# A change to a kernel

A Trainium2 kernel in raw Bass. Each change is traced through the code before it is run; then its result is given, and at the end why.

## The inputs

From the reference program:

~~~python
kernel_name = 'mk_conv_seq_d1_conv_nchw128_1a1f66'
_drawn_inputs = setup_inputs
def setup_inputs(seed: int = 0):
    np.random.seed(seed)
    _w = jnp.asarray
    def _rec_inputs():
        import jax
        import jax.numpy as jnp
        _gk = jax.random.key(seed)
        x = -0.0003957 + 1 * jax.random.normal(jax.random.fold_in(_gk, 1), (32, 128, 56, 56), jnp.float32)
        return x
    x = _rec_inputs()
    def _L0_conv_setup():
        import jax, jax.numpy as jnp
        import numpy as np
        POOL_K = 8
        THRESH = 0.05
        EPS = 1e-05
        def _round_ste(x):
            return x + jax.lax.stop_gradient(jnp.round(x) - x)
        def _quant_act_uint(x, scale, bits):
            n = 2.0 ** bits - 1.0
            return jnp.clip(_round_ste(x / scale), 0.0, n) * scale
        def _quant_weight_per_oc(w, bits):
            n = 2.0 ** (bits - 1) - 1.0
            s = jnp.max(jnp.abs(w), axis=(1, 2, 3), keepdims=True) / n
            return jnp.clip(_round_ste(w / s), -n, n) * s
        def _conv(x, w):
            return jax.lax.conv_general_dilated(x, w, window_strides=(1, 1), padding=((1, 1), (1, 1)), dimension_numbers=('NCHW', 'OIHW', 'NCHW'))
        def _predictor_mask(x):
            B, C, H, W = x.shape
            pooled = x.reshape(B, C, H // POOL_K, POOL_K, W // POOL_K, POOL_K).mean(axis=(3, 5))
            m = pooled >= THRESH
            m = jnp.repeat(jnp.repeat(m, POOL_K, axis=2), POOL_K, axis=3)
            return jax.lax.stop_gradient(m)
        key = jax.random.key(seed)
        k1, k2, k3 = jax.random.split(key, 3)
        x = jax.random.normal(k1, (32, 128, 56, 56), jnp.float32)
        w_high = jax.random.normal(k2, (128, 128, 3, 3), jnp.float32) * 0.05
        w_low = jax.random.normal(k3, (128, 128, 3, 3), jnp.float32) * 0.05
        return {'x': x, 'w_high': w_high, 'w_low': w_low, 'act_scale_high': jnp.float32(0.02), 'act_scale_low': jnp.float32(0.04)}
    _L0_conv_all = _L0_conv_setup()
    _L0_conv_in = {k: v for k, v in _L0_conv_all.items() if k in ('w_high', 'w_low', 'act_scale_high', 'act_scale_low', )}
    del _L0_conv_all
    return {
        "x": x,
        "L0_conv_w_high": _L0_conv_in["w_high"],
        "L0_conv_w_low": _L0_conv_in["w_low"],
        "L0_conv_act_scale_high": _L0_conv_in["act_scale_high"],
        "L0_conv_act_scale_low": _L0_conv_in["act_scale_low"],
    }
def setup_inputs(seed=0):
    import zlib
    import numpy as np
    out = dict(_drawn_inputs(seed))
    spreads = {}
    factors = {}
    for name, (base, spread) in spreads.items():
        noise = np.random.default_rng([zlib.crc32(name.encode()), seed]).standard_normal(out[name].shape)
        drawn = base * np.exp(spread * noise) if base else spread * noise
        out[name] = jnp.asarray(drawn.astype(out[name].dtype))
    for name, factor in factors.items():
        out[name] = (out[name] * factor).astype(out[name].dtype)
    return out
~~~

## The kernel

This version passes the check below.

~~~python
from contextlib import ExitStack
import concourse.bass as bass
from concourse import mybir
ALU = mybir.AluOpType
ACT = mybir.ActivationFunctionType
AX = mybir.AxisListType
F32 = mybir.dt.float32
F16 = mybir.dt.float16
I16 = mybir.dt.int16
U8 = mybir.dt.uint8
POOL = 8
THRESH = 0.05
EPS = 1e-5
TAPS = 9
BITS = {"h": (8, 8), "l": (4, 4)}
def conv_program(nc, x, w_high, w_low, scale_high, scale_low, y):
    B, C, H, W = x.shape
    OC = w_high.shape[0]
    P = 128
    assert C == P and OC == P and H == 56 and W % POOL == 0 and B % 2 == 0 and B >= 6
    BY, BX = H // POOL, W // POOL
    HW = H * W
    ROWS = POOL
    N = ROWS * W
    assert N <= 512
    PITCH = W + 2
    PLANE = (H + 2) * PITCH + 4
    PAIRS = 4
    BANDS = (("direct", 16), ("winograd", 0), ("direct", 40), ("winograd", 24), ("direct", 48))
    WINO = [row for kind, row in BANDS if kind == "winograd"]
    NW = len(WINO)
    WSTEP = (WINO[1] - WINO[0]) * PITCH
    UNITS = [(row, j) for kind, row in BANDS for j in ((None,) if kind == "direct" else range(4))]
    NU = len(UNITS)
    FIRST_STORE = 24
    FIRST_APPLY = 4
    POOL_PARTS = ((0, 1), (1, 2), (2, 3), (3, BY))
    HALVED = BY - 3
    EXTRA = 2 * 3
    MATS = TAPS + EXTRA
    BORDERS = 4 * 6
    xd = x.rearrange("b c h w -> b c (h w)")
    yd = y.rearrange("b c h w -> b c (h w)")
    with ExitStack() as ctx:
        def sb(name, shape, dt):
            return ctx.enter_context(nc.sbuf_tensor(name, shape, dt))
        def sem(name):
            return ctx.enter_context(nc.semaphore(name))
        psum = ctx.enter_context(nc.psum_tensor("psum", [P, 2 * PAIRS, 512], F32))
        xbuf = [sb(f"xbuf{p}", [P, HW], F32) for p in range(2)]
        ybuf = [sb(f"ybuf{p}", [P, HW], F32) for p in range(2)]
        rounded = {k: sb(f"rounded_{k}", [P, HW], t) for k, t in (("h", U8), ("l", I16))}
        clipped = {k: sb(f"clipped_{k}", [P, HW], F16) for k in "hl"}
        plane = {k: [sb(f"plane_{k}{p}", [P, PLANE], F16) for p in range(2)] for k in "hl"}
        v03 = {k: [sb(f"v03_{k}{p}", [P, NW, (2 * ROWS + 1) * PITCH + 4], F16) for p in range(2)] for k in "hl"}
        v1 = {k: [sb(f"v1_{k}{p}", [P, NW, ROWS * PITCH + 4], F16) for p in range(2)] for k in "hl"}
        v2 = {k: [sb(f"v2_{k}{p}", [P, NW, ROWS * PITCH + 4], F16) for p in range(2)] for k in "hl"}
        half_sum = sb("half_sum", [P, HALVED, POOL // 2 * W], F32)
        pooled = sb("pooled", [P, BY * BX], F32)
        chosen = {k: sb(f"chosen_{k}", [P, BY * BX], F16) for k in "hl"}
        mask = {k: sb(f"mask_{k}", [P, BY, W], F16) for k in "hl"}
        parts = [sb(f"parts{w}", [P, 4, N], F32) for w in range(NW)]
        sums = [sb(f"sums{w}", [P, 2, N], F32) for w in range(NW)]
        PART_AT = (0, 2, 3, 1)
        wraw = {k: sb(f"wraw_{k}", [P, C, TAPS], F32) for k in "hl"}
        wint = {k: sb(f"wint_{k}", [P, C, TAPS], I16) for k in "hl"}
        wq = {k: sb(f"wq_{k}", [P, MATS, C], F16) for k in "hl"}
        g02 = {k: sb(f"g02_{k}", [P, 3, C], F16) for k in "hl"}
        half_g1 = {k: sb(f"half_g1_{k}", [P, 3, C], F16) for k in "hl"}
        wT = {k: sb(f"wT_{k}", [P, MATS, OC], F16) for k in "hl"}
        ident = sb("ident", [P, P], F16)
        zero = sb("zero", [P, 1], F16)
        act_scale = {k: sb(f"act_scale_{k}", [P, 1], F32) for k in "hl"}
        inv_act = {k: sb(f"inv_act_{k}", [P, 1], F32) for k in "hl"}
        eps_int = {k: sb(f"eps_int_{k}", [P, 1], I16) for k in "hl"}
        q_eps = {k: sb(f"q_eps_{k}", [P, 1], F32) for k in "hl"}
        neg_q_eps = {k: sb(f"neg_q_eps_{k}", [P, 1], F32) for k in "hl"}
        w_max = {k: sb(f"w_max_{k}", [P, 1], F32) for k in "hl"}
        w_scale = {k: sb(f"w_scale_{k}", [P, 1], F32) for k in "hl"}
        w_inv = {k: sb(f"w_inv_{k}", [P, 1], F32) for k in "hl"}
        w_sum = {k: sb(f"w_sum_{k}", [P, 1], F32) for k in "hl"}
        out_scale = {k: sb(f"out_scale_{k}", [P, 1], F32) for k in "hl"}
        neg_out_scale = {k: sb(f"neg_out_scale_{k}", [P, 1], F32) for k in "hl"}
        bias_part = {k: sb(f"bias_part_{k}", [P, 1], F32) for k in "hl"}
        bias = sb("bias", [P, 1], F32)
        s_scales = sem("scales_loaded")
        s_w = {k: sem(f"w_loaded_{k}") for k in "hl"}
        s_ident = sem("ident_ready")
        s_chain = sem("setup_chain")
        s_act = sem("act_scales_ready")
        s_border = sem("borders_ready")
        s_out_scales = sem("out_scales_ready")
        s_wq = {k: sem(f"wq_ready_{k}") for k in "hl"}
        s_wt = {k: sem(f"w_transposed_{k}") for k in "hl"}
        s_wT = {k: sem(f"wT_ready_{k}") for k in "hl"}
        s_x = [sem(f"x_loaded{p}") for p in range(2)]
        s_half = sem("half_sums_ready")
        s_pooled = sem("x_pooled")
        s_chosen = sem("blocks_chosen")
        s_mask = sem("masks_ready")
        s_round = {k: sem(f"rounded_ready_{k}") for k in "hl"}
        s_clip = {k: sem(f"clipped_ready_{k}") for k in "hl"}
        s_plane = {k: sem(f"plane_ready_{k}") for k in "hl"}
        s_v = {k: sem(f"v_ready_{k}") for k in "hl"}
        s_high = sem("high_product")
        s_low = sem("low_product")
        s_part = sem("high_scaled")
        s_both = sem("both_scaled")
        s_sums = sem("sums_ready")
        s_merged = sem("band_merged")
        s_stored = [sem(f"y_stored{p}") for p in range(2)]
        block = ctx.enter_context(nc.Block())
        def rows(buf, at, count, step=1):
            return buf[:, at:at + count * step * PITCH].rearrange("p (h s w) -> p h s w", s=step, w=PITCH)[:, :, 0, 0:W]
        def moving(k, p, row, j, t):
            if j is None:
                return rows(plane[k][p], (row + t // 3) * PITCH + 1 + t % 3, ROWS)
            w = WINO.index(row)
            if j in (1, 2):
                return rows((v1, v2)[j - 1][k][p][:, w, :], 1 + t, ROWS)
            return rows(v03[k][p][:, w, :], (j // 3) * PITCH + 1 + t, ROWS, 2)
        def stationary(k, j, t):
            if j is None:
                return wT[k][:, t, :]
            return wT[k][:, {0: 0, 1: TAPS, 2: TAPS + 3, 3: 6}[j] + t, :]
        def first_image(n):
            return isinstance(n, int) and n == 0
        def early(n):
            return isinstance(n, int) and n < 2
        def loaded(i):
            return 16 * i + 16
        def over_images(eng, body):
            body(0, 0, 2)
            body(0, 1, 2)
            with eng.Fori(1, B // 2 - 1) as i:
                body(i, 0, 2)
                body(i, 1, 2)
            body(B // 2 - 1, 0, 1)
            body(B // 2 - 1, 1, 0)
        @block.sync
        def _(sp):
            for k, scale in (("h", scale_high), ("l", scale_low)):
                sp.dma_start(act_scale[k][:, :], scale.to_broadcast([P, 1])).then_inc(s_scales, 16)
            sp.dma_start(wraw["h"][:, :, :].rearrange("p c t -> p (c t)"),
                         w_high.rearrange("o c a b -> o (c a b)")).then_inc(s_w["h"], 16)
            sp.dma_start(xbuf[0][:, :], xd[0, :, :]).then_inc(s_x[0], 16)
            sp.dma_start(wraw["l"][:, :, :].rearrange("p c t -> p (c t)"),
                         w_low.rearrange("o c a b -> o (c a b)")).then_inc(s_w["l"], 16)
            sp.dma_start(xbuf[1][:, :], xd[1, :, :]).then_inc(s_x[1], 16)
            def load(i, p):
                n = 2 * (i - 1) + p
                sp.wait_ge(s_pooled, held(i, len(POOL_PARTS) * (n + 1)))
                sp.wait_ge(s_round["l"], held(i, 2 * n + 2))
                sp.wait_ge(s_round["h"], held(i, 2 * n + 2))
                sp.dma_start(xbuf[p][:, :], xd[bass.ds(2 * i + p, 1), :, :].rearrange("b c n -> (b c) n")
                             ).then_inc(s_x[p], 16)
            def held(i, value):
                return value if isinstance(i, int) else sp.snap(value)
            def step(i, p, ahead, last=False):
                n = 2 * i + p
                cut = FIRST_STORE * W
                all_units, all_bands = held(i, n * NU + NU), held(i, n * NW + NW)
                sp.wait_ge(s_merged, n * NW + 1)
                sp.dma_start(yd[bass.ds(n, 1), :, 0:cut].rearrange("b c n -> (b c) n"),
                             ybuf[p][:, 0:cut]).then_inc(s_stored[p], 16)
                if ahead:
                    load(i + 1 + p, 1 - p)
                sp.wait_ge(s_merged, all_bands)
                if not last:
                    sp.wait_ge(s_both, all_units)
                    sp.dma_start(yd[bass.ds(n, 1), :, cut:HW].rearrange("b c n -> (b c) n"),
                                 ybuf[p][:, cut:HW]).then_inc(s_stored[p], 16)
                else:
                    tail = BANDS[-1][1] * W
                    sp.dma_start(yd[n, :, cut:tail], ybuf[p][:, cut:tail]).then_inc(s_stored[p], 16)
                    sp.wait_ge(s_both, all_units)
                    sp.dma_start(yd[n, :, tail:HW], ybuf[p][:, tail:HW]).then_inc(s_stored[p], 16)
            load(1, 0)
            with sp.Fori(0, B // 2 - 2) as i:
                step(i, 0, True)
                step(i, 1, True)
            step(B // 2 - 2, 0, True)
            step(B // 2 - 2, 1, False)
            step(B // 2 - 1, 0, False)
            step(B // 2 - 1, 1, False, last=True)
            sp.wait_ge(s_stored[0], 32 * (B // 2))
            sp.wait_ge(s_stored[1], 32 * (B // 2) + 16)
        @block.gpsimd
        def _(pool):
            nc.gpsimd.memset(zero[:, :], 0.0).then_inc(s_ident, 1)
            nc.gpsimd.memset(ident[:, :], 0.0).then_inc(s_ident, 1)
            pool.wait_ge(s_ident, 2)
            nc.gpsimd.affine_select(out=ident[:, :], in_=ident[:, :], compare_op=ALU.not_equal, fill=1.0,
                                    base=0, pattern=[[-1, P]], channel_multiplier=1).then_inc(s_ident, 1)
            pool.wait_ge(s_act, 1)
            for k in "hl":
                for p in range(2):
                    top = plane[k][p][:, 0:PITCH + 2]
                    sides = plane[k][p][:, 2 * PITCH:(H + 1) * PITCH].rearrange("p (h w) -> p h w", w=PITCH)[:, :, 0:2]
                    bottom = plane[k][p][:, (H + 1) * PITCH:PLANE]
                    for part in (top, sides, bottom):
                        shape = list(part.shape)
                        src = zero[:, :].to_broadcast(shape) if len(shape) == 2 else \
                            zero[:, :].unsqueeze(2).to_broadcast(shape)
                        nc.gpsimd.tensor_scalar(part, src, neg_q_eps[k][:, 0:1], None, ALU.add
                                                ).then_inc(s_border, 1)
                    for buf, at in ((v03, 2 * ROWS * PITCH), (v2, ROWS * PITCH)):
                        nc.gpsimd.memset(buf[k][p][:, :, at:at + 2], 0.0).then_inc(s_border, 1)
                    closing = v1[k][p][:, :, ROWS * PITCH:ROWS * PITCH + 2]
                    nc.gpsimd.tensor_scalar(closing, zero[:, :].unsqueeze(2).to_broadcast(list(closing.shape)),
                                            neg_q_eps[k][:, 0:1], 2.0, ALU.add, ALU.mult).then_inc(s_border, 1)
            def half_sums(i, p):
                n = 2 * i + p
                pool.wait_ge(s_x[p], loaded(i))
                if not first_image(n):
                    pool.wait_ge(s_pooled, len(POOL_PARTS) * n)
                halves = xbuf[p][:, (BY - HALVED) * POOL * W:HW].rearrange("p (a y w) -> p a y w", a=HALVED, y=2)
                nc.gpsimd.tensor_tensor(half_sum[:, :, :], halves[:, :, 0, :], halves[:, :, 1, :], ALU.add
                                        ).then_inc(s_half, 1)
            def merge(n, p, w):
                last_unit = UNITS.index((WINO[w], 3))
                part = parts[w]
                pool.wait_ge(s_both, n * NU + last_unit + 1)
                if not first_image(n):
                    pool.wait_ge(s_merged, (n - 1) * NW + w + 1)
                for e, op in enumerate((ALU.add, ALU.subtract)):
                    nc.gpsimd.tensor_tensor(sums[w][:, e, :], part[:, PART_AT[1], :], part[:, PART_AT[2], :], op
                                            ).then_inc(s_sums, 1)
                pool.wait_ge(s_sums, 2 * (n * NW + w + 1))
                out = ybuf[p][:, WINO[w] * W:(WINO[w] + 2 * ROWS) * W]
                nc.gpsimd.tensor_tensor(out.rearrange("p (h e w) -> p e h w", e=2, w=W),
                                        part[:, 0:2, :].rearrange("p e (h w) -> p e h w", w=W),
                                        sums[w][:, :, :].rearrange("p e (h w) -> p e h w", w=W), ALU.add
                                        ).then_inc(s_merged, 1)
            half_sums(0, 0)
            half_sums(0, 1)
            def body(i, p, after):
                n = 2 * i + p
                if not early(n):
                    pool.wait_ge(s_stored[p], 32 * i)
                merge(n, p, 0)
                if after == 2:
                    half_sums(i + 1, p)
                merge(n, p, 1)
            over_images(pool, body)
        @block.tensor
        def _(pe):
            pe.wait_ge(s_ident, 3)
            for n, k in enumerate("hl"):
                pe.wait_ge(s_wq[k], 4)
                for t in range(MATS):
                    bank = psum[:, 2 * n + t // 8, :].bitcast(F16)
                    last = nc.tensor.transpose(bank[:, (t % 8) * OC:(t % 8 + 1) * OC], wq[k][:, t, :], ident[:, :])
                    if t == 7 or t == MATS - 1:
                        last.then_inc(s_wt[k], 1)
            for k in "hl":
                pe.wait_ge(s_wT[k], 2)
            pe.wait_ge(s_border, BORDERS)
            def body(i, p, _):
                n = 2 * i + p
                for u, (row, j) in enumerate(UNITS):
                    pair = u % PAIRS
                    back = PAIRS if u >= PAIRS else NU - max(c for c in range(NU) if c % PAIRS == pair) + u
                    if u >= PAIRS or not first_image(n):
                        pe.wait_ge(s_both, n * NU + u - back + 1)
                    for k, done in (("h", s_high), ("l", s_low)):
                        if u == 0:
                            pe.wait_ge(s_plane[k], 2 * n + 2)
                        if j == 0 and row == WINO[0]:
                            pe.wait_ge(s_v[k], 3 * n + 3)
                        count = TAPS if j is None else 3
                        for t in range(count):
                            last = nc.tensor.matmul(psum[:, 2 * pair + (k == "l"), 0:N], stationary(k, j, t),
                                                    moving(k, p, row, j, t), start=(t == 0), stop=(t == count - 1))
                        last.then_inc(done, 1)
            over_images(pe, body)
        @block.scalar
        def _(act):
            def cut(part):
                at = FIRST_APPLY * POOL * W
                return slice(0, at) if part == 0 else slice(at, HW)
            def quantise(k, i, p, part):
                n = 2 * i + p
                if part == 0:
                    act.wait_ge(s_x[p], loaded(i))
                    if not first_image(n):
                        act.wait_ge(s_clip[k], 2 * n)
                nc.scalar.activation(rounded[k][:, cut(part)], xbuf[p][:, cut(part)], ACT.Relu,
                                     scale=inv_act[k][:, 0:1]).then_inc(s_round[k], 1)
            def shift_high(n, part):
                act.wait_ge(s_round["h"], 2 * n + part + 1)
                if part == 0 and not first_image(n):
                    act.wait_ge(s_plane["h"], 2 * n)
                nc.scalar.activation(clipped["h"][:, cut(part)], rounded["h"][:, cut(part)], ACT.Identity,
                                     bias=neg_q_eps["h"][:, 0:1]).then_inc(s_clip["h"], 1)
            def masks(n):
                act.wait_ge(s_chosen, 2 * n + 2)
                for k in "hl":
                    if not first_image(n):
                        act.wait_ge(s_plane[k], 2 * n)
                    nc.scalar.copy(mask[k][:, :, :].rearrange("p a (b x) -> p (a b) x", x=POOL),
                                   chosen[k][:, :].unsqueeze(2).to_broadcast([P, BY * BX, POOL])
                                   ).then_inc(s_mask, 1)
            act.wait_ge(s_act, 1)
            for part in range(2):
                quantise("h", 0, 0, part)
            for part in range(2):
                shift_high(0, part)
            for part in range(2):
                quantise("l", 0, 0, part)
            masks(0)
            for part in range(2):
                quantise("l", 0, 1, part)
            for n, k in enumerate("hl"):
                for m, (t0, t1) in enumerate(((0, 8), (8, MATS))):
                    act.wait_ge(s_wt[k], m + 1)
                    bank = psum[:, 2 * n + m, :].bitcast(F16)
                    nc.scalar.copy(wT[k][:, t0:t1, :], bank[:, 0:(t1 - t0) * OC].rearrange("p (t o) -> p t o", o=OC)
                                   ).then_inc(s_wT[k], 1)
            act.wait_ge(s_out_scales, 1)
            def next_image(u, i, p):
                if u == 0:
                    masks(2 * i + p)
                    quantise("h", i, p, 0)
                    quantise("h", i, p, 1)
                if u == 3:
                    shift_high(2 * i + p, 0)
                if u == 5:
                    shift_high(2 * i + p, 1)
            def second_next_image(u, i, p):
                if u == 8:
                    quantise("l", i, p, 0)
                if u == 10:
                    quantise("l", i, p, 1)
            def body(i, p, after):
                n = 2 * i + p
                for u, (row, j) in enumerate(UNITS):
                    if after:
                        next_image(u, i + p, 1 - p)
                    if after == 2:
                        second_next_image(u, i + 1, p)
                    if u == 0 and not early(n):
                        act.wait_ge(s_stored[p], 32 * i)
                    if j == 0 and not first_image(n):
                        act.wait_ge(s_merged, (n - 1) * NW + WINO.index(row) + 1)
                    dst = ybuf[p][:, row * W:row * W + N] if j is None else parts[WINO.index(row)][:, PART_AT[j], :]
                    act.wait_ge(s_high, n * NU + u + 1)
                    nc.scalar.activation(dst, psum[:, 2 * (u % PAIRS), 0:N], ACT.Identity,
                                         bias=0.0 if j in (1, 2) else bias[:, 0:1],
                                         scale=(neg_out_scale if j == 3 else out_scale)["h"][:, 0:1]
                                         ).then_inc(s_part, 1)
            over_images(act, body)
        @block.vector
        def _(dve):
            chain = [0]
            def link(ins):
                chain[0] += 1
                ins.then_inc(s_chain, 1)
                dve.wait_ge(s_chain, chain[0])
            dve.wait_ge(s_scales, 32)
            for k in "hl":
                top = 2.0 ** BITS[k][0] - 1.0
                link(nc.vector.reciprocal(inv_act[k][:, :], act_scale[k][:, :]))
                link(nc.vector.tensor_scalar(eps_int[k][:, :], inv_act[k][:, :], EPS, 0.0, ALU.mult, ALU.max))
                link(nc.vector.tensor_scalar(q_eps[k][:, :], eps_int[k][:, :], top, None, ALU.min))
                last = nc.vector.tensor_scalar(neg_q_eps[k][:, :], q_eps[k][:, :], -1.0, None, ALU.mult)
                if k == "h":
                    link(last)
                else:
                    last.then_inc(s_act, 1)
            def quantise_weights(k):
                top = 2.0 ** (BITS[k][1] - 1) - 1.0
                dve.wait_ge(s_w[k], 16)
                link(nc.vector.tensor_reduce(w_max[k][:, :], wraw[k][:, :, :].rearrange("p c t -> p (c t)"), AX.X,
                                             ALU.max, apply_absolute_value=True))
                link(nc.vector.tensor_scalar(w_scale[k][:, :], w_max[k][:, :], 1.0 / top, None, ALU.mult))
                link(nc.vector.reciprocal(w_inv[k][:, :], w_scale[k][:, :]))
                link(nc.vector.tensor_scalar(wint[k][:, :, :], wraw[k][:, :, :], w_inv[k][:, 0:1], None, ALU.mult))
                nc.vector.tensor_scalar(wq[k][:, 0:TAPS, :].rearrange("p t c -> p c t"), wint[k][:, :, :], top, -top,
                                        ALU.min, ALU.max).then_inc(s_wq[k], 1)
                dve.wait_ge(s_wq[k], 1)
                nc.vector.tensor_tensor(g02[k][:, :, :], wq[k][:, 0:3, :], wq[k][:, 6:9, :], ALU.add
                                        ).then_inc(s_chain, 1)
                chain[0] += 1
                link(nc.vector.tensor_scalar(half_g1[k][:, :, :], wq[k][:, 3:6, :], 0.5, None, ALU.mult))
                for m, op in enumerate((ALU.add, ALU.subtract)):
                    at = TAPS + 3 * m
                    nc.vector.scalar_tensor_tensor(wq[k][:, at:at + 3, :], g02[k][:, :, :], 0.5, half_g1[k][:, :, :],
                                                   ALU.mult, op).then_inc(s_wq[k], 1)
                link(nc.vector.tensor_reduce(w_sum[k][:, :], wq[k][:, 0:TAPS, :].rearrange("p t c -> p (t c)"), AX.X,
                                             ALU.add))
                link(nc.vector.tensor_tensor(out_scale[k][:, :], w_scale[k][:, :], act_scale[k][:, :], ALU.mult))
                link(nc.vector.tensor_scalar(neg_out_scale[k][:, :], out_scale[k][:, :], -1.0, None, ALU.mult))
                link(nc.vector.tensor_tensor(bias_part[k][:, :], w_sum[k][:, :], q_eps[k][:, :], ALU.mult))
                nc.vector.tensor_tensor(bias_part[k][:, :], bias_part[k][:, :], out_scale[k][:, :], ALU.mult
                                        ).then_inc(s_wq[k], 1)
            def pool_image(i, p, part):
                a0, a1 = POOL_PARTS[part]
                if part == 0:
                    dve.wait_ge(s_x[p], loaded(i))
                if a1 == BY:
                    dve.wait_ge(s_half, 2 * i + p + 1)
                    blocks = half_sum[:, :, :].rearrange("p a (y b x) -> p a b y x", b=BX, x=POOL)
                else:
                    blocks = xbuf[p][:, a0 * POOL * W:a1 * POOL * W].rearrange(
                        "p (a y b x) -> p a b y x", y=POOL, b=BX, x=POOL)
                nc.vector.tensor_reduce(pooled[:, a0 * BX:a1 * BX].rearrange("p (a b) -> p a b", b=BX), blocks,
                                        AX.XY, ALU.add).then_inc(s_pooled, 1)
            def choose(n):
                dve.wait_ge(s_pooled, len(POOL_PARTS) * (n + 1))
                if not first_image(n):
                    dve.wait_ge(s_mask, 2 * n)
                for k, op in (("h", ALU.is_ge), ("l", ALU.is_lt)):
                    nc.vector.tensor_scalar(chosen[k][:, :], pooled[:, :], 1.0 / POOL ** 2, THRESH, ALU.mult, op
                                            ).then_inc(s_chosen, 1)
            def clip_low(n):
                dve.wait_ge(s_round["l"], 2 * n + 2)
                nc.vector.tensor_scalar(clipped["l"][:, :], rounded["l"][:, :], 2.0 ** BITS["l"][0] - 1.0,
                                        q_eps["l"][:, 0:1], ALU.min, ALU.subtract).then_inc(s_clip["l"], 2)
            def apply_mask(k, n, p, part):
                a0, a1 = ((0, FIRST_APPLY), (FIRST_APPLY, BY))[part]
                if part == 0:
                    dve.wait_ge(s_clip[k], 2 * n + 2)
                    dve.wait_ge(s_mask, 2 * n + 2)
                    if not early(n):
                        dve.wait_ge(s_low, (n - 1) * NU)
                inside = rows(plane[k][p], PITCH + 2 + a0 * POOL * PITCH, (a1 - a0) * POOL)
                nc.vector.tensor_tensor(
                    inside.rearrange("p (a y) w -> p a y w", y=POOL),
                    clipped[k][:, a0 * POOL * W:a1 * POOL * W].rearrange("p (a y w) -> p a y w", y=POOL, w=W),
                    mask[k][:, a0:a1, :].unsqueeze(2).to_broadcast([P, a1 - a0, POOL, W]),
                    ALU.mult).then_inc(s_plane[k], 1)
            def transform(k, n, p, which):
                dve.wait_ge(s_plane[k], 2 * n + 2)
                def source(r, count, step):
                    flat = plane[k][p][:, :]
                    at = (WINO[0] + r) * PITCH
                    if step == 1:
                        return bass.AP(flat.tensor, flat.offset + at, [list(flat.ap[0]), [WSTEP, NW], [1, count * PITCH]])
                    return bass.AP(flat.tensor, flat.offset + at,
                                   [list(flat.ap[0]), [WSTEP, NW], [step * PITCH, count], [1, PITCH]])
                if which == 0:
                    nc.vector.tensor_tensor(v03[k][p][:, :, 0:2 * ROWS * PITCH], source(0, 2 * ROWS, 1),
                                            source(2, 2 * ROWS, 1), ALU.subtract).then_inc(s_v[k], 1)
                else:
                    dst, op = ((v1, ALU.add), (v2, ALU.subtract))[which - 1]
                    nc.vector.tensor_tensor(
                        dst[k][p][:, :, 0:ROWS * PITCH].rearrange("p b (h w) -> p b h w", w=PITCH),
                        source(2, ROWS, 2), source(1, ROWS, 2), op).then_inc(s_v[k], 1)
            quantise_weights("h")
            for part in range(len(POOL_PARTS)):
                pool_image(0, 0, part)
            choose(0)
            clip_low(0)
            for k in "hl":
                for part in range(2):
                    apply_mask(k, 0, 0, part)
                if k == "h":
                    quantise_weights("l")
                    dve.wait_ge(s_wq["l"], 4)
                    nc.vector.tensor_tensor(bias[:, :], bias_part["h"][:, :], bias_part["l"][:, :], ALU.add
                                            ).then_inc(s_out_scales, 1)
            for k in "hl":
                if k == "h":
                    dve.wait_ge(s_border, BORDERS)
                for which in range(3):
                    transform(k, 0, 0, which)
            for part in range(len(POOL_PARTS)):
                pool_image(0, 1, part)
            choose(1)
            def next_image(u, i, p):
                m = 2 * i + p
                if u == 0:
                    clip_low(m)
                    apply_mask("l", m, p, 0)
                    apply_mask("l", m, p, 1)
                if u in (1, 2):
                    transform("l", m, p, u)
                if u == 5:
                    apply_mask("h", m, p, 0)
                    apply_mask("h", m, p, 1)
                    transform("h", m, p, 0)
                if u in (6, 7):
                    transform("h", m, p, u - 5)
                if u == 10:
                    transform("l", m, p, 0)
            def second_next_image(u, i, p):
                if u in (3, 4):
                    pool_image(i, p, u - 3)
                if u in (8, 9):
                    pool_image(i, p, u - 6)
                if u == 10:
                    choose(2 * i + p)
            def body(i, p, after):
                n = 2 * i + p
                for u, (row, j) in enumerate(UNITS):
                    if after == 2:
                        second_next_image(u, i + 1, p)
                    if after:
                        next_image(u, i + p, 1 - p)
                    dve.wait_ge(s_low, n * NU + u + 1)
                    dve.wait_ge(s_part, n * NU + u + 1)
                    part = ybuf[p][:, row * W:row * W + N] if j is None else parts[WINO.index(row)][:, PART_AT[j], :]
                    nc.vector.scalar_tensor_tensor(part, psum[:, 2 * (u % PAIRS) + 1, 0:N],
                                                   (neg_out_scale if j == 3 else out_scale)["l"][:, 0:1],
                                                   part, ALU.mult, ALU.add).then_inc(s_both, 1)
            over_images(dve, body)
def kernel(x, L0_conv_w_high, L0_conv_w_low, L0_conv_act_scale_high, L0_conv_act_scale_low):
    import numpy as np
    import concourse.bacc as bacc
    from concourse.bass_utils import run_bass_kernel_spmd
    nc = bacc.Bacc("TRN2", target_bir_lowering=False, num_devices=1)
    arrays, args = {}, []
    for name, a in (("x", x), ("w_high", L0_conv_w_high), ("w_low", L0_conv_w_low),
                    ("act_scale_high", L0_conv_act_scale_high), ("act_scale_low", L0_conv_act_scale_low)):
        a = np.ascontiguousarray(a)
        if a.ndim < 2:
            a = a.reshape(1, 1)
        arrays[name] = a
        args.append(nc.dram_tensor(name, a.shape, mybir.dt.from_np(a.dtype), kind="ExternalInput").ap())
    b, _, h, w = arrays["x"].shape
    y = nc.dram_tensor("y", (b, arrays["w_high"].shape[0], h, w), F32, kind="ExternalOutput").ap()
    conv_program(nc, *args, y)
    result = run_bass_kernel_spmd(nc, [arrays], core_ids=[0])
    return result.results[0]["y"]
~~~

## The check

Each version is built for the chip and then run in the instruction-level simulator with its race detector on. The run must end, and the outputs must be finite and agree with the reference within bounds. A version can fail by a data race, a semaphore race, a deadlock, NaN or inf, wrong values, a read of memory that it has not written, or a refusal by the build. The simulator fills memory that was never written with NaN and refuses most reads of bytes that still belong to an earlier tile.

## Change 1, to the kernel above

~~~diff
--- before.py
+++ after.py
@@ -38,7 +38,7 @@
     HALVED = BY - 3
     EXTRA = 2 * 3
     MATS = TAPS + EXTRA
-    BORDERS = 4 * 6
+    BORDERS = 2 * 6
     xd = x.rearrange("b c h w -> b c (h w)")
     yd = y.rearrange("b c h w -> b c (h w)")
     with ExitStack() as ctx:
@@ -65,11 +65,12 @@
         wraw = {k: sb(f"wraw_{k}", [P, C, TAPS], F32) for k in "hl"}
         wint = {k: sb(f"wint_{k}", [P, C, TAPS], I16) for k in "hl"}
         wq = {k: sb(f"wq_{k}", [P, MATS, C], F16) for k in "hl"}
-        g02 = {k: sb(f"g02_{k}", [P, 3, C], F16) for k in "hl"}
-        half_g1 = {k: sb(f"half_g1_{k}", [P, 3, C], F16) for k in "hl"}
+        half_g = sb("half_g", [P, TAPS, C], F16)
+        half_g02 = sb("half_g02", [P, 3, C], F16)
         wT = {k: sb(f"wT_{k}", [P, MATS, OC], F16) for k in "hl"}
         ident = sb("ident", [P, P], F16)
         zero = sb("zero", [P, 1], F16)
+        warm = sb("warm", [P, 1], F16)
         act_scale = {k: sb(f"act_scale_{k}", [P, 1], F32) for k in "hl"}
         inv_act = {k: sb(f"inv_act_{k}", [P, 1], F32) for k in "hl"}
         eps_int = {k: sb(f"eps_int_{k}", [P, 1], I16) for k in "hl"}
@@ -86,9 +87,10 @@
         s_scales = sem("scales_loaded")
         s_w = {k: sem(f"w_loaded_{k}") for k in "hl"}
         s_ident = sem("ident_ready")
-        s_chain = sem("setup_chain")
+        s_chain = {e: sem(f"setup_chain_{e}") for e in ("vector", "gpsimd")}
+        s_w_inv = {k: sem(f"w_inv_ready_{k}") for k in "hl"}
         s_act = sem("act_scales_ready")
-        s_border = sem("borders_ready")
+        s_border = [sem(f"borders_ready{p}") for p in range(2)]
         s_out_scales = sem("out_scales_ready")
         s_wq = {k: sem(f"wq_ready_{k}") for k in "hl"}
         s_wt = {k: sem(f"w_transposed_{k}") for k in "hl"}
@@ -137,16 +139,38 @@
                 body(i, 1, 2)
             body(B // 2 - 1, 0, 1)
             body(B // 2 - 1, 1, 0)
+        TURN_BANK = {"h": 2 * PAIRS - 4, "l": 2 * PAIRS - 2}
+        def setup_link(eng, name):
+            count = [0]
+            def link(ins):
+                count[0] += 1
+                ins.then_inc(s_chain[name], 1)
+                eng.wait_ge(s_chain[name], count[0])
+            return link
+        def integer_weights(eng, ops, link, k):
+            top = 2.0 ** (BITS[k][1] - 1) - 1.0
+            eng.wait_ge(s_w_inv[k], 1)
+            link(ops.tensor_scalar(wint[k][:, :, :], wraw[k][:, :, :], w_inv[k][:, 0:1], 1.0, ALU.mult, ALU.mult))
+            ops.tensor_scalar(wq[k][:, 0:TAPS, :].rearrange("p t c -> p c t"), wint[k][:, :, :], top, -top,
+                              ALU.min, ALU.max).then_inc(s_wq[k], 1)
+            eng.wait_ge(s_wq[k], 1)
+            if k == "l":
+                eng.wait_ge(s_wq["h"], 3)
+            link(ops.tensor_scalar(half_g[:, :, :], wq[k][:, 0:TAPS, :], 0.5, 1.0, ALU.mult, ALU.mult))
+            link(ops.tensor_tensor(half_g02[:, :, :], half_g[:, 0:3, :], half_g[:, 6:9, :], ALU.add))
+            for m, op in enumerate((ALU.add, ALU.subtract)):
+                at = TAPS + 3 * m
+                ops.tensor_tensor(wq[k][:, at:at + 3, :], half_g02[:, :, :], half_g[:, 3:6, :], op
+                                  ).then_inc(s_wq[k], 1)
         @block.sync
         def _(sp):
             for k, scale in (("h", scale_high), ("l", scale_low)):
                 sp.dma_start(act_scale[k][:, :], scale.to_broadcast([P, 1])).then_inc(s_scales, 16)
-            sp.dma_start(wraw["h"][:, :, :].rearrange("p c t -> p (c t)"),
-                         w_high.rearrange("o c a b -> o (c a b)")).then_inc(s_w["h"], 16)
-            sp.dma_start(xbuf[0][:, :], xd[0, :, :]).then_inc(s_x[0], 16)
-            sp.dma_start(wraw["l"][:, :, :].rearrange("p c t -> p (c t)"),
-                         w_low.rearrange("o c a b -> o (c a b)")).then_inc(s_w["l"], 16)
-            sp.dma_start(xbuf[1][:, :], xd[1, :, :]).then_inc(s_x[1], 16)
+            for k, w in (("h", w_high), ("l", w_low)):
+                sp.dma_start(wraw[k][:, :, :].rearrange("p c t -> p (c t)"),
+                             w.rearrange("o c a b -> o (c a b)")).then_inc(s_w[k], 16)
+            for p in range(2):
+                sp.dma_start(xbuf[p][:, :], xd[p, :, :]).then_inc(s_x[p], 16)
             def load(i, p):
                 n = 2 * (i - 1) + p
                 sp.wait_ge(s_pooled, held(i, len(POOL_PARTS) * (n + 1)))
@@ -193,8 +217,8 @@
             nc.gpsimd.affine_select(out=ident[:, :], in_=ident[:, :], compare_op=ALU.not_equal, fill=1.0,
                                     base=0, pattern=[[-1, P]], channel_multiplier=1).then_inc(s_ident, 1)
             pool.wait_ge(s_act, 1)
-            for k in "hl":
-                for p in range(2):
+            def borders(p):
+                for k in "hl":
                     top = plane[k][p][:, 0:PITCH + 2]
                     sides = plane[k][p][:, 2 * PITCH:(H + 1) * PITCH].rearrange("p (h w) -> p h w", w=PITCH)[:, :, 0:2]
                     bottom = plane[k][p][:, (H + 1) * PITCH:PLANE]
@@ -202,13 +226,13 @@
                         shape = list(part.shape)
                         src = zero[:, :].to_broadcast(shape) if len(shape) == 2 else \
                             zero[:, :].unsqueeze(2).to_broadcast(shape)
-                        nc.gpsimd.tensor_scalar(part, src, neg_q_eps[k][:, 0:1], None, ALU.add
-                                                ).then_inc(s_border, 1)
+                        nc.gpsimd.tensor_scalar(part, src, neg_q_eps[k][:, 0:1], 1.0, ALU.add, ALU.mult
+                                                ).then_inc(s_border[p], 1)
                     for buf, at in ((v03, 2 * ROWS * PITCH), (v2, ROWS * PITCH)):
-                        nc.gpsimd.memset(buf[k][p][:, :, at:at + 2], 0.0).then_inc(s_border, 1)
+                        nc.gpsimd.memset(buf[k][p][:, :, at:at + 2], 0.0).then_inc(s_border[p], 1)
                     closing = v1[k][p][:, :, ROWS * PITCH:ROWS * PITCH + 2]
                     nc.gpsimd.tensor_scalar(closing, zero[:, :].unsqueeze(2).to_broadcast(list(closing.shape)),
-                                            neg_q_eps[k][:, 0:1], 2.0, ALU.add, ALU.mult).then_inc(s_border, 1)
+                                            neg_q_eps[k][:, 0:1], 2.0, ALU.add, ALU.mult).then_inc(s_border[p], 1)
             def half_sums(i, p):
                 n = 2 * i + p
                 pool.wait_ge(s_x[p], loaded(i))
@@ -232,7 +256,10 @@
                                         part[:, 0:2, :].rearrange("p e (h w) -> p e h w", w=W),
                                         sums[w][:, :, :].rearrange("p e (h w) -> p e h w", w=W), ALU.add
                                         ).then_inc(s_merged, 1)
+            borders(0)
+            integer_weights(pool, nc.gpsimd, setup_link(pool, "gpsimd"), "l")
             half_sums(0, 0)
+            borders(1)
             half_sums(0, 1)
             def body(i, p, after):
                 n = 2 * i + p
@@ -241,21 +268,21 @@
                 merge(n, p, 0)
                 if after == 2:
                     half_sums(i + 1, p)
-                merge(n, p, 1)
+                if after:
+                    merge(n, p, 1)
             over_images(pool, body)
         @block.tensor
         def _(pe):
             pe.wait_ge(s_ident, 3)
-            for n, k in enumerate("hl"):
-                pe.wait_ge(s_wq[k], 4)
+            def turn_weights(k):
+                pe.wait_ge(s_wq[k], 3)
                 for t in range(MATS):
-                    bank = psum[:, 2 * n + t // 8, :].bitcast(F16)
+                    bank = psum[:, TURN_BANK[k] + t // 8, :].bitcast(F16)
                     last = nc.tensor.transpose(bank[:, (t % 8) * OC:(t % 8 + 1) * OC], wq[k][:, t, :], ident[:, :])
                     if t == 7 or t == MATS - 1:
                         last.then_inc(s_wt[k], 1)
-            for k in "hl":
-                pe.wait_ge(s_wT[k], 2)
-            pe.wait_ge(s_border, BORDERS)
+            turn_weights("h")
+            turn_weights("l")
             def body(i, p, _):
                 n = 2 * i + p
                 for u, (row, j) in enumerate(UNITS):
@@ -265,6 +292,10 @@
                         pe.wait_ge(s_both, n * NU + u - back + 1)
                     for k, done in (("h", s_high), ("l", s_low)):
                         if u == 0:
+                            if first_image(n):
+                                pe.wait_ge(s_wT[k], 2)
+                            if early(n):
+                                pe.wait_ge(s_border[p], BORDERS)
                             pe.wait_ge(s_plane[k], 2 * n + 2)
                         if j == 0 and row == WINO[0]:
                             pe.wait_ge(s_v[k], 3 * n + 3)
@@ -301,22 +332,24 @@
                     nc.scalar.copy(mask[k][:, :, :].rearrange("p a (b x) -> p (a b) x", x=POOL),
                                    chosen[k][:, :].unsqueeze(2).to_broadcast([P, BY * BX, POOL])
                                    ).then_inc(s_mask, 1)
+            def turned_weights(k):
+                for m, (t0, t1) in enumerate(((0, 8), (8, MATS))):
+                    act.wait_ge(s_wt[k], m + 1)
+                    bank = psum[:, TURN_BANK[k] + m, :].bitcast(F16)
+                    nc.scalar.copy(wT[k][:, t0:t1, :], bank[:, 0:(t1 - t0) * OC].rearrange("p (t o) -> p t o", o=OC)
+                                   ).then_inc(s_wT[k], 1)
+            act.wait_ge(s_ident, 2)
+            nc.scalar.activation(warm[:, :], zero[:, :], ACT.Relu)
             act.wait_ge(s_act, 1)
+            turned_weights("h")
             for part in range(2):
                 quantise("h", 0, 0, part)
-            for part in range(2):
-                shift_high(0, part)
-            for part in range(2):
-                quantise("l", 0, 0, part)
+            shift_high(0, 0)
             masks(0)
+            shift_high(0, 1)
+            turned_weights("l")
             for part in range(2):
                 quantise("l", 0, 1, part)
-            for n, k in enumerate("hl"):
-                for m, (t0, t1) in enumerate(((0, 8), (8, MATS))):
-                    act.wait_ge(s_wt[k], m + 1)
-                    bank = psum[:, 2 * n + m, :].bitcast(F16)
-                    nc.scalar.copy(wT[k][:, t0:t1, :], bank[:, 0:(t1 - t0) * OC].rearrange("p (t o) -> p t o", o=OC)
-                                   ).then_inc(s_wT[k], 1)
             act.wait_ge(s_out_scales, 1)
             def next_image(u, i, p):
                 if u == 0:
@@ -352,11 +385,7 @@
             over_images(act, body)
         @block.vector
         def _(dve):
-            chain = [0]
-            def link(ins):
-                chain[0] += 1
-                ins.then_inc(s_chain, 1)
-                dve.wait_ge(s_chain, chain[0])
+            link = setup_link(dve, "vector")
             dve.wait_ge(s_scales, 32)
             for k in "hl":
                 top = 2.0 ** BITS[k][0] - 1.0
@@ -368,32 +397,21 @@
                     link(last)
                 else:
                     last.then_inc(s_act, 1)
-            def quantise_weights(k):
-                top = 2.0 ** (BITS[k][1] - 1) - 1.0
+            def weight_scales(k):
                 dve.wait_ge(s_w[k], 16)
                 link(nc.vector.tensor_reduce(w_max[k][:, :], wraw[k][:, :, :].rearrange("p c t -> p (c t)"), AX.X,
                                              ALU.max, apply_absolute_value=True))
-                link(nc.vector.tensor_scalar(w_scale[k][:, :], w_max[k][:, :], 1.0 / top, None, ALU.mult))
-                link(nc.vector.reciprocal(w_inv[k][:, :], w_scale[k][:, :]))
-                link(nc.vector.tensor_scalar(wint[k][:, :, :], wraw[k][:, :, :], w_inv[k][:, 0:1], None, ALU.mult))
-                nc.vector.tensor_scalar(wq[k][:, 0:TAPS, :].rearrange("p t c -> p c t"), wint[k][:, :, :], top, -top,
-                                        ALU.min, ALU.max).then_inc(s_wq[k], 1)
-                dve.wait_ge(s_wq[k], 1)
-                nc.vector.tensor_tensor(g02[k][:, :, :], wq[k][:, 0:3, :], wq[k][:, 6:9, :], ALU.add
-                                        ).then_inc(s_chain, 1)
-                chain[0] += 1
-                link(nc.vector.tensor_scalar(half_g1[k][:, :, :], wq[k][:, 3:6, :], 0.5, None, ALU.mult))
-                for m, op in enumerate((ALU.add, ALU.subtract)):
-                    at = TAPS + 3 * m
-                    nc.vector.scalar_tensor_tensor(wq[k][:, at:at + 3, :], g02[k][:, :, :], 0.5, half_g1[k][:, :, :],
-                                                   ALU.mult, op).then_inc(s_wq[k], 1)
+                link(nc.vector.tensor_scalar(w_scale[k][:, :], w_max[k][:, :], 1.0 / (2.0 ** (BITS[k][1] - 1) - 1.0),
+                                             None, ALU.mult))
+                nc.vector.reciprocal(w_inv[k][:, :], w_scale[k][:, :]).then_inc(s_w_inv[k], 1)
+            def output_scales(k):
+                dve.wait_ge(s_wq[k], 3)
                 link(nc.vector.tensor_reduce(w_sum[k][:, :], wq[k][:, 0:TAPS, :].rearrange("p t c -> p (t c)"), AX.X,
                                              ALU.add))
                 link(nc.vector.tensor_tensor(out_scale[k][:, :], w_scale[k][:, :], act_scale[k][:, :], ALU.mult))
                 link(nc.vector.tensor_scalar(neg_out_scale[k][:, :], out_scale[k][:, :], -1.0, None, ALU.mult))
                 link(nc.vector.tensor_tensor(bias_part[k][:, :], w_sum[k][:, :], q_eps[k][:, :], ALU.mult))
-                nc.vector.tensor_tensor(bias_part[k][:, :], bias_part[k][:, :], out_scale[k][:, :], ALU.mult
-                                        ).then_inc(s_wq[k], 1)
+                link(nc.vector.tensor_tensor(bias_part[k][:, :], bias_part[k][:, :], out_scale[k][:, :], ALU.mult))
             def pool_image(i, p, part):
                 a0, a1 = POOL_PARTS[part]
                 if part == 0:
@@ -447,24 +465,25 @@
                     nc.vector.tensor_tensor(
                         dst[k][p][:, :, 0:ROWS * PITCH].rearrange("p b (h w) -> p b h w", w=PITCH),
                         source(2, ROWS, 2), source(1, ROWS, 2), op).then_inc(s_v[k], 1)
-            quantise_weights("h")
+            weight_scales("h")
+            integer_weights(dve, nc.vector, link, "h")
+            weight_scales("l")
             for part in range(len(POOL_PARTS)):
                 pool_image(0, 0, part)
             choose(0)
+            nc.vector.tensor_scalar(rounded["l"][:, :], xbuf[0][:, :], inv_act["l"][:, 0:1], 0.0, ALU.mult, ALU.max
+                                    ).then_inc(s_round["l"], 2)
             clip_low(0)
             for k in "hl":
                 for part in range(2):
                     apply_mask(k, 0, 0, part)
-                if k == "h":
-                    quantise_weights("l")
-                    dve.wait_ge(s_wq["l"], 4)
-                    nc.vector.tensor_tensor(bias[:, :], bias_part["h"][:, :], bias_part["l"][:, :], ALU.add
-                                            ).then_inc(s_out_scales, 1)
+            dve.wait_ge(s_border[0], BORDERS)
             for k in "hl":
-                if k == "h":
-                    dve.wait_ge(s_border, BORDERS)
                 for which in range(3):
                     transform(k, 0, 0, which)
+                output_scales(k)
+            nc.vector.tensor_tensor(bias[:, :], bias_part["h"][:, :], bias_part["l"][:, :], ALU.add
+                                    ).then_inc(s_out_scales, 1)
             for part in range(len(POOL_PARTS)):
                 pool_image(0, 1, part)
             choose(1)
@@ -504,6 +523,21 @@
                     nc.vector.scalar_tensor_tensor(part, psum[:, 2 * (u % PAIRS) + 1, 0:N],
                                                    (neg_out_scale if j == 3 else out_scale)["l"][:, 0:1],
                                                    part, ALU.mult, ALU.add).then_inc(s_both, 1)
+                    if not after and (row, j) == (WINO[-1], 3):
+                        merge_last(n, p)
+            def merge_last(n, p):
+                w = NW - 1
+                dve.wait_ge(s_both, n * NU + UNITS.index((WINO[w], 3)) + 1)
+                dve.wait_ge(s_merged, (n - 1) * NW + w + 1)
+                for e, op in enumerate((ALU.add, ALU.subtract)):
+                    nc.vector.tensor_tensor(sums[w][:, e, :], parts[w][:, PART_AT[1], :], parts[w][:, PART_AT[2], :],
+                                            op).then_inc(s_sums, 1)
+                dve.wait_ge(s_sums, 2 * (n * NW + w + 1))
+                out = ybuf[p][:, WINO[w] * W:(WINO[w] + 2 * ROWS) * W]
+                nc.vector.tensor_tensor(out.rearrange("p (h e w) -> p e h w", e=2, w=W),
+                                        parts[w][:, 0:2, :].rearrange("p e (h w) -> p e h w", w=W),
+                                        sums[w][:, :, :].rearrange("p e (h w) -> p e h w", w=W), ALU.add
+                                        ).then_inc(s_merged, 1)
             over_images(dve, body)
 def kernel(x, L0_conv_w_high, L0_conv_w_low, L0_conv_act_scale_high, L0_conv_act_scale_low):
     import numpy as np
~~~

### Trace

1. Hunks in order.
- `BORDERS` goes from 24 to 12, with `s_border` one semaphore per parity.
- `g02`, `half_g1` become shared `half_g`, `half_g02`; `warm` is new.
- `s_chain` splits per engine; `s_w_inv` is new.
- `TURN_BANK` (h: banks 4, 5; l: banks 6, 7), `setup_link` and `integer_weights` are new.
- sync reorders the first loads.
- gpsimd: `borders(p)`, `integer_weights` for "l", and `merge(n, p, 1)` only `if after`.
- tensor: `turn_weights`, waiting `s_wq` 3; `s_wT` and `s_border[p]` waits move inside the body.
- scalar: `warm` activation, `turned_weights`, reordered setup; no "l" rounding of image 0.
- vector: weights split up, image 0 "l" rounding, `output_scales`, and `merge_last` (touching `sums[1]`, `parts[1]`, `ybuf`, `s_sums`, `s_merged`).

2. Border counts. Per p: two k, each 3 plane parts + 2 memsets + 1 closing = 6, so 12 = `2 * 6`. This agrees with `BORDERS`.

3. Weights. "h" on Vector: `s_w_inv["h"]` is raised by the reciprocal, then `integer_weights` waits for it. `s_wq["h"]` goes 1, then 2 and 3 from the two combinations. Is `half_g` overwritten too early by the Pool's "l"? Its write follows `eng.wait_ge(s_wq["h"], 3)`, and 3 needs both last readers on Vector. The Pool reads `wraw["l"]`, which landed before `s_w_inv["l"]` because Vector waited `s_w["l"]` 16 first. The values are integers up to 127, halved and summed in steps of 0.5 up to 190.5, exact in fp16. All operands are in SBUF, so the Pool may touch them. The separate `s_chain` entries leave one incrementer each.

4. Transposes. "h" fills banks 4 and 5, "l" 6 and 7. Could the main loop overwrite them before ScalarE copies? At n=0, u=0 uses banks 0 and 1, and both `pe.wait_ge(s_wT[k], 2)` waits precede u=1. Units 2 and 3 use banks 4 to 7 after that. PE waits for `s_wq[k]` 3, which is the new total. This is closed by the `s_wT` waits.

5. Setup for deadlock. Scalar waits for `s_act`, then `s_wt["h"]` (Vector's "h" weights, then PE), and rounds "h". `masks(0)` waits for `s_chosen` 2, which Vector raises after pooling image 0. That needs `s_half` 1 from the Pool, after `borders(0)` and "l" weights. Those need `s_w_inv["l"]`, issued before pooling on Vector. Vector then applies masks after `s_clip["h"]` 2 and `s_mask` 2, both reachable. `s_out_scales` follows `output_scales`, whose `s_wq` waits are met by step 3. No cycle appears.

6. `s_round["l"]`. Vector now adds 2 for image 0, and ScalarE adds 1 + 1 for image 1. Can they mix? `quantise("l", 0, 1, 0)` waits for `s_clip["l"]` ≥ 2, which only `clip_low(0)` gives after `s_round["l"]` 2. They are ordered, and the same wait protects `rounded["l"]`. The Vector read of `xbuf[0]` follows the `s_x[0]` wait in `pool_image`, and the reload in `load(1, 0)` waits `s_round["l"]` 2.

7. `warm`. `act.wait_ge(s_ident, 2)` needs both memsets, so `zero` is written. Nobody reads `warm`.

8. Borders of parity 1. Vector formerly waited for all 24; it now waits only for `s_border[0]`. In body n=0, u=1, `transform("l", 1, 1, 1)` reads `plane["l"][1]`, side borders included. What orders those reads after `borders(1)`? Vector's `pool_image(0, 1, 3)` waits `s_half` ≥ 2, raised by `half_sums(0, 1)`, issued by the Pool after `borders(1)`. The Trainium skill states that a Pool core starts its share of instruction N+1 only after finishing N, and that completion needs all eight cores. So completion of that half sum covers the border writes on every core. The order is indirect but present. PE has its own `s_border[p]` wait for n=1.

9. The split merge. WINO is (0, 24), NW=2, NU=11; units 1–4 and 6–9 are Winograd. For n=0, a middle image and n=30 (B=32), `after` is 2 or 1, so the Pool does both merges. There `s_sums` and `s_merged` have one incrementer. At n=31, `after` is 0: the Pool does w=0 and Vector does w=1 after u=9.

10. Data of `merge_last`, n=31. It waits `s_both` 351 for parts, then `s_merged` ≥ (30)*2+2 = 62, meaning image 30's merges. It writes `sums[1]`, whose last reader was the Pool's merge of image 30. `ybuf[1]` rows 24–39 follow the old store through ScalarE's `s_stored[1]` wait and `s_part`. The buffers themselves look protected from it.

11. Semaphores at n=31. Before the image `s_merged` is 62 and `s_sums` is 124. The Pool's `merge(31, 1, 0)` waits `s_both` 346, adds 2 to `s_sums`, waits `s_sums` ≥ 2*(62+1) = 126, then raises `s_merged`. Vector's `merge_last` adds 2 to `s_sums`, waits 128, then raises `s_merged`.
Is Vector held until the Pool's w=0 merge has ended? Its waits before the sums are `s_both` 351 (its own increments) and `s_merged` 62, already true before the Pool's merge of image 31. ScalarE's j==0 waits in image 31 ask for `s_merged` 61 and 62, so they do not carry the order either. PE waits only on `s_both`.
So Vector's two `s_sums` increments are concurrent with the Pool's wait for 126: that wait can be met by Vector's pair, or by one from each engine, while the Pool's own sums are unfinished.

12. `s_merged` likewise. SP's `sp.wait_ge(s_merged, n * NW + 1)` is 63, meant for w=0, then rows 0–23 are stored. Vector's `s_sums` ≥ 128 does require all four sums (124+2+2), so the Pool's w=0 sums have ended, but not its final add into `ybuf[1]`. Vector's increment can therefore give 63 first, and SP would store rows 0–15 unmerged. On likely timing the Pool finishes w=0 during units 5–9, so the values would probably be right; the ambiguity still stands on the order of the code.

13. Remaining tail: the last `all_bands` wait of 64 needs both increments, so it ends and is unambiguous. No hang follows.

14. Weighing. Weight, bank, border and rounding changes close. The fault is that `s_sums` and `s_merged` take increments from Pool and Vector in the last image with nothing ordering them against the waits for 126 and 63. The data race on `ybuf[1]` is only its consequence when the wrong increment meets the wait. The forecast is a semaphore race, with some room for a detector that follows only the order that happens.

Verdict before the run: it fails with a semaphore race (chance of passing: 17 in 100).

### Result

The version failed with a semaphore race.

~~~text
SemaphoreRace: DVE (I-2103) increments semaphore 136:sums_ready from 126 to 127 and is not ordered after Pool (I-378)'s wait for it >= 126, which can be met by Pool (I-375) (incremented it to 125), Pool (I-376) (incremented it to 126) and also by Pool (I-375) (incremented it to 125) and this update: on hardware the wait may pass after either.
~~~

## Trying a fix

Step 11 found it: Pool I-375 and I-376 raise `sums_ready` to 125 and 126 for `merge(31, 1, 0)`, while DVE I-2103 is the first sum in `merge_last`. Its `s_merged` wait asks only for 62, not the 63 that would prove the Pool's band finished; that also closes step 12.

~~~diff
--- before.py
+++ after.py
@@ -529,5 +529,5 @@
                 w = NW - 1
                 dve.wait_ge(s_both, n * NU + UNITS.index((WINO[w], 3)) + 1)
-                dve.wait_ge(s_merged, (n - 1) * NW + w + 1)
+                dve.wait_ge(s_merged, n * NW + w)
                 for e, op in enumerate((ALU.add, ALU.subtract)):
                     nc.vector.tensor_tensor(sums[w][:, e, :], parts[w][:, PART_AT[1], :], parts[w][:, PART_AT[2], :],
~~~

The wait becomes 31 * 2 + 1 = 63, which only the Pool's final add for w=0 can supply, after its wait for 126. Vector's increments to 127 and 128 then follow that wait, and its 64 follows everything SP's wait for 63 counted. The Pool needs `s_both` 346, already raised by Vector, so no cycle forms. The main risk is a hidden fault elsewhere, such as the indirect ordering of the parity 1 borders. Chance of passing: 90 in 100.

The patched version passed the check.

The run confirms that `n * NW + w` closes the reported race and that nothing else stops the check; the patched version was not run on a chip. It cures the fault, in step 12's wait for 63 as well, and Vector still merges the last band. Given up is the overlap of Vector's band 1 merge, and of its unit 10 behind it, with the Pool's band 0 merge of image 31. The border order of step 8 stays indirect.

## Why change 1 failed

The deciding rule: an increment that a wait for at least a count did not count is safe when it is ordered after that wait, or after the increments which the wait counted. Vector's increments in image 31 were ordered after neither.

In the kernel before the change Pool alone raised both semaphores, with its own waits between the merges.

On a chip nothing orders the early store against Pool's final add, so a wrong output is possible. Pool starts band 0 about five units earlier and likely finishes first; not run.

The trace in hindsight. The forecast was right. Step 11 decided it, with the mix of increments from both engines at the wait for 126. Step 12's second ambiguity, on `s_merged` at 63, does not appear in the message; the patched version removes it with the same wait. One clause of step 11 is false: PE does not wait only on `s_both`, since its body also waits on `s_plane[k]` and `s_v[k]`; Vector alone raises both, for image 31 before that image's units, so they do not carry the order either and the conclusion stands. Step 12's "On likely timing the Pool finishes w=0 during units 5–9" is a guess about timing. The indirect border ordering in step 8, and steps 3 to 7, concern lines that the patched version keeps, and it passed the check.

To carry over. When one iteration of a job moves to a second engine, recount every semaphore that the job raises and waits on: if both engines raise it, take each wait on it, whichever engine waits, and check that every increment which the wait does not count is ordered after that wait or after the increments that it counts.
